# A change to a kernel

A Trainium2 kernel in Tile. Each change is traced through the code before it is run; then its result is given, and at the end why.

## The inputs

From the reference program:

~~~python
kernel_name = 'mk_adj_preln_d1_adj_256_c98efe'
def setup_inputs(seed: int = 0):
    np.random.seed(seed)
    _w = jnp.asarray
    def _rec_inputs():
        import jax
        import jax.numpy as jnp
        _gk = jax.random.key(seed)
        x = 7.22e-05 + 1 * jax.random.normal(jax.random.fold_in(_gk, 1), (32, 512, 256), jnp.float32)
        _w = (1.0 + jnp.arange(512, dtype=jnp.float32)) ** -0.5
        _w = _w / _w.mean()
        _pij = jnp.clip(0.0625 * _w[:, None] * _w[None, :], 0.0, 1.0)
        _a = jax.random.uniform(jax.random.fold_in(_gk, 2), (32, 512, 512)) < _pij
        _a = jnp.logical_or(_a, jnp.swapaxes(_a, -1, -2))
        _a = jnp.logical_or(_a, jnp.eye(512, dtype=bool))
        _af = _a.astype(jnp.float32)
        adj = _af
        return x, adj
    x, adj = _rec_inputs()
    def _L0_gnn_setup():
        import jax, jax.numpy as jnp
        import numpy as np
        from jax import lax
        DIM = 256
        EPS = 1e-05
        def _bn(h, g, b, m, v):
            scale = g / jnp.sqrt(v + EPS)
            return h * scale[None, :, None] + (b - m * scale)[None, :, None]
        def _conv1d(h, w, pad):
            return lax.conv_general_dilated(h, w, window_strides=(1,), padding=[(pad, pad)], dimension_numbers=('NCH', 'OIH', 'NCH'))
        key = jax.random.key(seed)
        ks = jax.random.split(key, 16)
        bs, n, d = (16, 2048, DIM)
        s = 0.05
        return {'x': jax.random.normal(ks[0], (bs, n, d), jnp.float32), 'mask': jnp.ones((bs, n, n), jnp.float32), 'w_se': jax.random.normal(ks[1], (3, d), jnp.float32) * s, 'b_se': jnp.zeros((3,), jnp.float32), 'conv1_w': jax.random.normal(ks[2], (d, d, 1), jnp.float32) * s, 'bn1_g': jnp.ones((d,), jnp.float32), 'bn1_b': jnp.zeros((d,), jnp.float32), 'bn1_m': jnp.zeros((d,), jnp.float32), 'bn1_v': jnp.ones((d,), jnp.float32), 'conv2_w': jax.random.normal(ks[3], (d, d, 17), jnp.float32) * s, 'bn2_g': jnp.ones((d,), jnp.float32), 'bn2_b': jnp.zeros((d,), jnp.float32), 'bn2_m': jnp.zeros((d,), jnp.float32), 'bn2_v': jnp.ones((d,), jnp.float32), 'w_msg': jax.random.normal(ks[4], (d, d), jnp.float32) * s, 'b_msg': jnp.zeros((d,), jnp.float32), 'w_ih': jax.random.normal(ks[5], (3 * d, 2 * d), jnp.float32) * s, 'b_ih': jnp.zeros((3 * d,), jnp.float32), 'w_hh': jax.random.normal(ks[6], (3 * d, d), jnp.float32) * s, 'b_hh': jnp.zeros((3 * d,), jnp.float32)}
    _L0_gnn_all = _L0_gnn_setup()
    _L0_gnn_in = {k: v for k, v in _L0_gnn_all.items() if k in ('w_se', 'b_se', 'conv1_w', 'bn1_g', 'bn1_b', 'bn1_m', 'bn1_v', 'conv2_w', 'bn2_g', 'bn2_b', 'bn2_m', 'bn2_v', 'w_msg', 'b_msg', 'w_ih', 'b_ih', 'w_hh', 'b_hh', )}
    del _L0_gnn_all
    return {
        "x": x,
        "adj": adj,
        "L0_gnn_w_se": _L0_gnn_in["w_se"],
        "L0_gnn_b_se": _L0_gnn_in["b_se"],
        "L0_gnn_conv1_w": _L0_gnn_in["conv1_w"],
        "L0_gnn_bn1_g": _L0_gnn_in["bn1_g"],
        "L0_gnn_bn1_b": _L0_gnn_in["bn1_b"],
        "L0_gnn_bn1_m": _L0_gnn_in["bn1_m"],
        "L0_gnn_bn1_v": _L0_gnn_in["bn1_v"],
        "L0_gnn_conv2_w": _L0_gnn_in["conv2_w"],
        "L0_gnn_bn2_g": _L0_gnn_in["bn2_g"],
        "L0_gnn_bn2_b": _L0_gnn_in["bn2_b"],
        "L0_gnn_bn2_m": _L0_gnn_in["bn2_m"],
        "L0_gnn_bn2_v": _L0_gnn_in["bn2_v"],
        "L0_gnn_w_msg": _L0_gnn_in["w_msg"],
        "L0_gnn_b_msg": _L0_gnn_in["b_msg"],
        "L0_gnn_w_ih": _L0_gnn_in["w_ih"],
        "L0_gnn_b_ih": _L0_gnn_in["b_ih"],
        "L0_gnn_w_hh": _L0_gnn_in["w_hh"],
        "L0_gnn_b_hh": _L0_gnn_in["b_hh"],
    }
~~~

## The kernel

This version passes the check below. Parts that the changes do not touch are left out, as marked.

~~~python
from contextlib import ExitStack
import concourse.bass as bass
import concourse.tile as tile
from concourse import mybir
from concourse.masks import make_identity
from concourse._compat import with_exitstack
F32 = mybir.dt.float32
AF = mybir.ActivationFunctionType
ALU = mybir.AluOpType
PSUM = bass.MemoryType.PSUM
P = 128
EPS = 1e-5
TAPS = 17
PAD = 8
_VECS = [
    ("bn1_g", 2), ("bn1_b", 2), ("bn1_m", 2), ("bn1_v", 2),
    ("bn2_g", 2), ("bn2_b", 2), ("bn2_m", 2), ("bn2_v", 2),
    ("b_ih", 6), ("b_hh", 6),
]
_COL = {}
_NCOL = 0
for _n, _w in _VECS:
# ... lines 23 to 25 left out
G = 4
U = 29
Q = 18
STARTS = (0, 116, 252, 388, 523, 658, 793, 928)
NG = len(STARTS) - 1
UG = max(j - i for i, j in zip(STARTS, STARTS[1:]))
PER = (STARTS[-1] - STARTS[1]) / (NG - 1) / U
TURNED = 8
LEAD = 9
LONE = 6
ORDER = (3, 0, 4, 2, 1)
GSCALE = (0.5, -0.5, -1.0 / 6.0, 1.0 / 6.0, 1.0)
# ... lines 38 to 53 left out
):
    nc = tc.nc
    B, N, D = x.shape
    NT = N // P
    ND = D // P
    NH, NZ, RV = ND * UG, 2 * ND * UG, ND * (UG + 1)
    def sizes(g):
        nu = STARTS[g + 1] - STARTS[g]
        return nu, ND * nu, 2 * ND * nu, ND * (nu + 1)
    const = ctx.enter_context(tc.tile_pool(name="const", bufs=1))
    front = ctx.enter_context(tc.tile_pool(name="front", bufs=2))
    cv = ctx.enter_context(tc.tile_pool(name="cv", bufs=1))
    dram = ctx.enter_context(tc.tile_pool(name="dram", bufs=1, space=bass.MemoryType.DRAM))
    acc = ctx.enter_context(tc.tile_pool(name="acc", bufs=3, space=PSUM))
    gps = ctx.enter_context(tc.tile_pool(name="gps", bufs=3, space=PSUM))
    first_ctx = ExitStack()
    cps = first_ctx.enter_context(tc.tile_pool(name="cps", bufs=2, space=PSUM))
    ctx.enter_context(tc.manual_schedule())
    late = None
    now = 5.0
    LAG = 0.6
    def elements(t):
        n = 1
        for k in t.shape[1:]:
            n *= k
        return n
    class Engine:
        def __init__(self, engine, fixed, each):
            self.engine, self.fixed, self.each, self.free = engine, fixed, each, 0.0
        def behind(self, other):
            self.free = max(self.free, other.free + 0.1)
        def __getattr__(self, name):
            def issue(*tiles, **more):
                size = max(elements(t) for t in tiles if hasattr(t, "shape"))
                self.free = max(self.free, now) + self.fixed + self.each * size
                getattr(self.engine, name)(*tiles, **more)
            return issue
    dve, act = Engine(nc.vector, 0.12, 0.00108), Engine(nc.scalar, 0.16, 0.0009)
    def matmul(ps, lhsT, rhs, **more):
        nonlocal now
        now += max(0.223, 0.005 + elements(ps) / 600.0)
        nc.tensor.matmul(ps, lhsT, rhs, **more)
    def turn(ps, a):
        nonlocal now
        now += 0.11
        nc.tensor.transpose(ps, a, ident)
    def keep_warm(n):
        for _ in range(n):
            nc.tensor.transpose(unused[:, :P], ident, ident)
    def matmul_sum(ps, pairs):
        for i, (lhsT, rhs) in enumerate(pairs):
            matmul(ps, lhsT, rhs, start=(i == 0), stop=(i == len(pairs) - 1))
    def bank():
        return gps.tile([P, N], F32, name="ps_g")
    LATER = []
    def later(t, f):
        LATER.append((t, f))
        LATER.sort(key=lambda e: e[0])
    def settle():
        while LATER:
            LATER.pop(0)[1]()
    STORES = []
    def store_at(t, dst, src):
        todo = [lambda: nc.gpsimd.dma_start(dst, src)]
        def run():
            if todo:
                todo.pop()()
        STORES.append(run)
        later(t, run)
    def settle_stores():
        while STORES:
            STORES.pop(0)()
    XS, HT, HB, HR, HR_AT, HG, XN, XR = {}, {}, {}, {}, {}, {}, {}, {}
    NORMS, NORM_AT = {}, {}
    ARRIVES = (0.0, 7.0, 11.0, 13.0)
    HD = {b: dram.tile([P, ND, N], F32, name=f"hd{b}") for b in range(B)}
    XD_ = {b: dram.tile([N, D], F32, name=f"xd{b}") for b in range(TURNED, B)}
    CD = {b: dram.tile([P, ND, N], F32, name=f"cd{b}") for b in range(B)}
    ND_ = {(b, d): dram.tile([P, N], F32, name=f"nd{b}_{d}") for b in range(B) for d in range(ND)}
    begun = told = 0
    def fetch(b, xs=None):
        XS[b] = front.tile([P, NT, D], F32, name="x_sb", bufs=2) if xs is None else xs
        step = NT // 2 if b == 0 else NT
        for c in range(0, NT, step):
            nc.sync.dma_start(
                XS[b][:, c : c + step], x[b].rearrange("(c p) d -> p c d", p=P)[:, c : c + step]
            )
    def load(b, xs=None):
        if b not in XS:
            fetch(b, xs)
        NORMS[b] = norm(b)
        NORM_AT[b] = max(now + 7.0, 50.0) if b >= G else ARRIVES[b]
    def load_row(b):
        if b not in HR:
            settle_stores()
            HR[b] = front.tile([P, ND, N], F32, name="hT", bufs=2)
            nc.sync.dma_start(HR[b], HD[b])
            HR_AT[b] = now + 8.0
    def load_graph(b):
        if b < B and b not in HG and begun > b:
            settle_stores()
            HG[b] = front.tile([P, ND, N], F32, name="hTg", bufs=1)
            nc.sync.dma_start(HG[b], HD[b])
    def load_gates(b):
        if b >= B or b in HB:
            return
        settle_stores()
        HB[b] = late.tile([P, ND, N], F32, name="hTb", bufs=2)
        nc.sync.dma_start(HB[b], HD[b])
    def load_conv(b):
        if b < B and b not in XC and evacuated.get(b, 1e9) <= now:
            XC[b] = late.tile([P, ND, N], F32, name="xconv", bufs=2)
            nc.sync.dma_start(XC[b], CD[b])
            XC_AT[b] = now + 7.0
    def residual(b):
        if b not in XC or b in RES or now < XC_AT[b]:
            return
        dve.tensor_tensor(XC[b], XC[b], HB[b], op=ALU.add)
        RES[b] = 1e9
        def relu():
            act.activation(XC[b], XC[b], AF.Relu)
            RES[b] = act.free + LAG
        later(dve.free + 0.3, relu)
    def load_sums(b, d):
        if b < B and (b, d) not in XN:
            settle_stores()
            XN[b, d] = late.tile([P, N], F32, name="xnb", bufs=2)
            nc.sync.dma_start(XN[b, d], ND_[b, d])
    fetch(0)
    fetch(1)
    vec = const.tile([P, _NCOL], F32)
    nc.sync.dma_start(vec, vecs)
    w1 = const.tile([P, ND, D], F32)
    nc.sync.dma_start(w1, conv1_w)
    prep_ctx = ExitStack()
    prep = prep_ctx.enter_context(tc.tile_pool(name="prep", bufs=1))
    wraw = prep.tile([P, ND, 2, 3, 3, D], F32)
    nc.gpsimd.memset(wraw[:, :, 0, 0, 0, :], 0.0)
    wflat = wraw.rearrange("p i a b c o -> p i (a b c) o")
    wmsg = const.tile([P, ND, D + 3], F32)
    bmsg = const.tile([P, D + 3], F32)
    ident = const.tile([P, P], F32)
    make_identity(nc, ident)
    mhalf = const.tile([P, 4], F32)
    nc.gpsimd.memset(mhalf, -0.5)
    def rsqrt(dst, var):
        n = dst.shape[-1]
        t = front.tile([P, 4], F32, name="veps")
        dve.tensor_scalar(t[:, :n], var, EPS, None, op0=ALU.add)
        nc.gpsimd.tensor_tensor(dst, t[:, :n], mhalf[:, :n], op=ALU.pow)
    def bn_affine(name):
        g, bb, m, v = (vec[:, _COL[f"{name}_{k}"] : _COL[f"{name}_{k}"] + ND] for k in "gbmv")
        sc = const.tile([P, ND], F32, name=f"{name}_scale")
        sh = const.tile([P, ND], F32, name=f"{name}_shift")
        rs = front.tile([P, ND], F32, name="bn_rs")
        rsqrt(rs, v)
        dve.tensor_tensor(sc, g, rs, op=ALU.mult)
        t = front.tile([P, ND], F32, name="bn_t")
        dve.tensor_tensor(t, m, sc, op=ALU.mult)
        dve.tensor_tensor(sh, bb, t, op=ALU.subtract)
        return sc, sh
    h1 = const.tile([P, Q * RV], F32)
    def input_of(g):
        return h1[:, : Q * sizes(g)[3]].rearrange("p (q i v) -> p q i v", q=Q, i=ND)
    def zeros(g):
        at = input_of(g)
        for b in range(B + 1):
            v = U * b - STARTS[g]
            if 0 <= v <= sizes(g)[0]:
                nc.gpsimd.memset(at[:, : Q if v == sizes(g)[0] else LEAD, :, v : v + 1], 0.0)
                if v > 0:
                    nc.gpsimd.memset(at[:, Q - 1 : Q, :, v - 1 : v], 0.0)
    zeros(0)
    class Graphs:
        def __init__(self):
            self.masks, self.asked = {}, 0
            self.aug = front.tile([P, NT, 5], F32, name="aug", bufs=1)
            self.augr = front.tile([P, NT, 4, 32], F32, name="augr", bufs=1)
            self.augl = front.tile([P, NT, 32], F32, name="augl", bufs=1)
            nc.gpsimd.memset(self.aug, 1.0)
            nc.gpsimd.memset(self.augr, 0.0)
            nc.gpsimd.memset(self.augl, -1.0)
            self.left = front.tile([P, P], F32, name="left", bufs=1)
            self.right = front.tile([P, N], F32, name="right", bufs=1)
        def ask(self, more):
            for k in range(self.asked, min(self.asked + more, NT * B)):
                b, c = k // NT, k % NT
                m = self.masks[b, c] = front.tile([P, N], F32, name="m_sb", bufs=4)
# ... lines 242 to 252 left out
    def norm(b):
        xs = XS[b]
        st = front.tile([P, NT, 6], F32, name="st")
        mv = front.tile([P, NT, 2], F32, name="mv")
        rstd = front.tile([P, NT], F32, name="rstd")
        shift = front.tile([P, NT], F32, name="shift")
# ... lines 259 to 266 left out
        for c0 in range(0, NT, step):
# ... lines 268 to 272 left out
            for c in range(c0, c0 + step):
                act.activation(
                    xs[:, c, :], xs[:, c, :], AF.Identity if b < TURNED else AF.Relu,
                    bias=shift[:, c : c + 1], scale=rstd[:, c : c + 1],
                )
                if c % 2:
                    yield act.free + LAG
    def norm_some(b):
        if now < NORM_AT[b]:
            return False
        NORM_AT[b] = next(NORMS[b], NORM_AT[b])
        if NORMS[b].gi_frame is None:
            del NORMS[b]
        return True
    def norm_t(b, d):
        xn = XS[b]
        if d == 0:
            settle_stores()
            HT[b] = front.tile([P, ND, N], F32, name="hT", bufs=2)
        ps = bank()
        for c in range(NT):
            turn(ps[:, c * P : (c + 1) * P], xn[:, c, d * P : (d + 1) * P])
        act.activation(HT[b][:, d, :], ps, AF.Relu)
        if d == ND - 1:
            XS.pop(b)
            store_at(act.free + 0.4, HD[b], HT[b])
    def conv1(g, b, o):
        hT = HT[b] if g == 0 else HR[b]
        v0, at = U * b - STARTS[g], input_of(g)
        first, last = max(0, -v0), min(U, sizes(g)[0] - v0)
        n0 = Q * first - LEAD if first else 0
        n1 = Q * last + LEAD if last < U else N
        ps = bank()
        matmul_sum(
            ps[:, : n1 - n0],
            [(w1[:, i, o * P : (o + 1) * P], hT[:, i, n0:n1]) for i in range(ND)],
        )
        full = N // Q if last == U else last + 1
        parts = [
            (slice(LEAD, Q), first, full - first, Q * first),
# ... lines 313 to 320 left out
        if last == U:
# ... lines 322 to 324 left out
            )
    def fives(src, n, rv, new, again=None):
        flat = src.rearrange("p q e -> p (q e)")
        def get(k, some=n):
            return src[:, k : k + 3 * some - 2 : 3, :]
        def sub(dst, a, b):
            some = n if a < 3 else n - 1
            dve.tensor_tensor(dst[:, :some, :], get(a, some), get(b, some), op=ALU.subtract)
            if a > 2:
                at = [src[:, 3 * n - 3 + b, :], flat[:, (b - 3) * rv + 1 : (b - 2) * rv + 1]]
                dve.tensor_tensor(
                    dst[:, some, :], flat[:, (a - 3) * rv + 1 : (a - 2) * rv + 1], at[b > 2],
                    op=ALU.subtract,
                )
        def less2(dst, a, b):
            dve.scalar_tensor_tensor(dst, a, -2.0, b, op0=ALU.mult, op1=ALU.add)
        d1 = new()
# ... lines 342 to 364 left out
    def phases(name, n, rv, bufs):
        t = cv.tile([P, n * RV], F32, name=name, bufs=bufs)
        return t[:, : n * rv].rearrange("p (q e) -> p q e", e=rv)
    def operands(g):
        rv = sizes(g)[3]
        h = h1[:, : Q * rv].rearrange("p (q e) -> p q e", q=Q)
        for x1 in fives(h, 6, rv, lambda: phases("x1", 6, rv, 2), again=True):
            yield None
            if x1 is not None:
                yield from fives(x1, 2, rv, lambda: phases("x2", 2, rv, 6))
    def ends(x2, rv):
        xd = phases("xd", 2, rv, 2)
        d0 = x2[:, 0, :]
        d02 = bass.AP(d0.tensor, d0.offset, [d0.ap[0], (1, 2), (1, rv)])
        dve.tensor_tensor(
            xd, d02, x2[:, 1:2, :].to_broadcast([P, 2, rv]), op=ALU.subtract
        )
        return xd
    WD = [dram.tile([P, 3, ND, D], F32, name=f"wd{n}") for n in range(25)]
    def taps_of(get, new, inplace):
        t = new()
        dve.scalar_tensor_tensor(t, get(1), 2.0, get(0), op0=ALU.mult, op1=ALU.add)
        dve.scalar_tensor_tensor(t, get(2), 4.0, t, op0=ALU.mult, op1=ALU.add)
        yield t
        yield get(0)
        yield get(2)
        t = new()
        dve.tensor_tensor(t, get(0), get(1), op=ALU.subtract)
        dve.tensor_tensor(t, t, get(2), op=ALU.add)
        yield t
        s = t if inplace else new()
        dve.scalar_tensor_tensor(s, get(1), 2.0, t, op0=ALU.mult, op1=ALU.add)
        yield s
    WS, W_AT = [], []
    def new_w():
        return cv.tile([P, 3, ND, D], F32, name="w", bufs=3)
    def weights_first():
        outer = [
            taps_of(
                lambda k, i=i: wraw[:, i, :, :, k, :],
                lambda i=i: prep.tile([P, 2, 3, D], F32, name=f"g{i}", bufs=1),
                True,
            )
            for i in range(ND)
        ]
        for j1 in ORDER:
            g = []
            for o in outer:
                g.append(next(o))
                yield 0.0
            inner = [
                taps_of(
                    lambda k, i=i: g[i][:, :, k, :],
                    lambda i=i: prep.tile([P, 2, D], F32, name=f"gg{i}", bufs=2),
                    False,
                )
                for i in range(ND)
            ]
            for j2 in ORDER:
                gg = []
                for i in range(ND):
                    gg.append(next(inner[i]))
                    yield 0.0
                yield dve.free + 0.1
                w = new_w()
                for i in range(ND):
                    act.activation(
                        w[:, :2, i, :], gg[i], AF.Copy, scale=GSCALE[j1] * GSCALE[j2]
                    )
                nc.scalar.dma_start(WD[len(WS)][:, :2], w[:, :2])
                WS.append(w)
                W_AT.append(act.free + LAG)
                yield 0.0
    def weights_again(m):
        w = new_w()
        k = slice(1, 2) if m % 25 == LONE else slice(0, 2 if m < 50 else 3)
        nc.sync.dma_start(w[:, k], WD[m % 25][:, k])
        WS.append(w)
        W_AT.append(now + 7.0)
    thirds = set()
    def third_weight(m):
        if m in thirds or m % 25 == LONE:
            return
        thirds.add(m)
        w = WS[m]
        dve.tensor_tensor(w[:, 2], w[:, 0], w[:, 1], op=ALU.add)
        later(dve.free + 0.4, lambda: nc.gpsimd.dma_start(WD[m % 25][:, 2], w[:, 2]))
        W_AT[m] = dve.free + LAG
    SUMS = []
    summed_to = 0
    sums_at = 0.0
    read = 0
    def sum_all(to=1e9):
        nonlocal summed_to
        while SUMS and summed_to < to:
            summed_to += 1
            SUMS.pop(0)[1]()
    def summed(g):
        nonlocal read
        y = None
        _, nh, nz, _ = sizes(g)
        def columns(name, **more):
            return cv.tile([P, NZ], F32, name=name, **more)[:, :nz]
        def add(dst, a, b, op=ALU.add):
            SUMS.append((sums_at, lambda: dve.tensor_tensor(dst, a, b, op=op)))
        def onto(f, z, op=ALU.add):
            SUMS.append((
                sums_at, lambda: dve.tensor_tensor(y[:, :, f], y[:, :, f], z, op=op)
            ))
        def more(dst, a, k, b, op=ALU.add):
            SUMS.append((
                sums_at, lambda: dve.scalar_tensor_tensor(dst, a, k, b, op0=ALU.mult, op1=op)
            ))
        def both(dst, ps):
            nonlocal bank_at, sums_at
            act.activation(dst.rearrange("p (h n) -> p h n", h=2), ps, AF.Copy)
            bank_at = sums_at = act.free + LAG
        for j1 in ORDER:
            got = yield
            sum_all(read)
            n3 = columns("n", bufs=2)
            both(n3, got)
            got = yield
            sum_all()
            settle()
            z = cv.tile([P, 3 * NZ], F32, name="z")[:, : 3 * nz].rearrange("p (e n) -> p e n", e=3)
            zends = z[:, 0:3:2, :]
            both(z[:, 0, :], got)
            add(z[:, 0, :], z[:, 0, :], n3)
            got = yield
            both(z[:, 2, :], got)
# ... lines 496 to 507 left out
            if j1 == 3:
                def first(z=z):
                    nonlocal y
                    y = cv.tile([P, 9 * NZ], F32, name="y")[:, : 9 * nz].rearrange("p (e f n) -> p e f n", e=3, f=3)
                    for f in range(3):
                        later(dve.free + 0.1, lambda f=f: act.activation(
                            y[:, :, f], z, AF.Copy, scale=float(1 << f)
                        ))
                SUMS.append((None, first))
            elif j1 in (0, 4):
                onto(j1 // 2, z)
            else:
                for f in range(3):
                    onto(f, z, ALU.subtract if (f, j1) == (1, 2) else ALU.add)
        SUMS.append((sums_at, lambda: EVAC.extend(
            (dve.free + 0.3, y, g, b, o) for b in batches(g) for o in range(ND)
        )))
        yield
    EVAC, PARTS = [], []
    def batches(g):
        return range(STARTS[g] // U, (STARTS[g + 1] - 1) // U + 1)
    def evacuate():
        t, y, g, b, o = EVAC[0]
        if now < t or act.free > now + 0.3 or len(PARTS) > 2 and now < PARTS[-3]:
            return False
        EVAC.pop(0)
        nu, nh, _, _ = sizes(g)
        v0 = U * b - STARTS[g]
        first, last = max(0, -v0), min(U, nu - v0)
        c = o * nu + v0 + first
        part = late.tile([P, Q * U], F32, name="part", bufs=3)[:, : Q * (last - first)]
        act.activation(
            part.rearrange("p (u h k) -> p k h u", h=2, k=9),
            y.rearrange("p e f (h n) -> p (e f) h n", h=2)[:, :, :, c : c + last - first],
            AF.Identity, bias=bn2_sh[:, o : o + 1], scale=bn2_sc[:, o : o + 1],
        )
        act.free += 0.7
        PARTS.append(act.free + 5.0)
        n0, n1 = Q * first, min(Q * last, N)
        later(act.free + 0.4, lambda: nc.gpsimd.dma_start(CD[b][:, o, n0:n1], part[:, : n1 - n0]))
        if o == ND - 1 and last == U:
            evacuated[b] = PARTS[-1]
        return True
    AHEAD = 3
    XC, XC_AT, RES, evacuated = {}, {}, {}, {}
    X2, X_AT, XD = [], [], {}
    at_product = 0
    wide = in_product = exp_waits = False
    pair = None
    freed, made, made_at, bank_at = -1, 0, 0.0, 0.0
    def all_operands():
        for g in range(NG):
            yield from operands(g)
    xs = all_operands()
    def operand_some():
# ... lines 563 to 565 left out
        if len(X2) == 25 * (made - 1) and now < made_at:
            return False
        got = next(xs)
        if got is not None:
            X2.append(got)
            X_AT.append(dve.free + LAG)
            if len(X2) % 25 == 21:
                freed = len(X2) // 25
        return True
    prepare, prepare_at = weights_first(), 26.0
    def prepare_some():
        nonlocal prepare_at
        if len(WS) >= 25 or len(WS) >= at_product + 3 or now < prepare_at:
            return False
        prepare_at = next(prepare)
        return True
    def convolution():
        nonlocal at_product, cps, wide, in_product, pair
        def product(ps, *terms, clear=(True, True)):
            for o in range(ND):
                pairs = [
                    (w[:, k, i, o * P : (o + 1) * P], t[:, at + i * (nu + 1) : at + i * (nu + 1) + nu])
                    for k, t, at in terms
                    for i in range(ND)
                ]
                for n, (lhsT, rhs) in enumerate(pairs):
                    matmul(
                        ps[:, o * nu : (o + 1) * nu], lhsT, rhs,
                        start=(n == 0 and clear[o]), stop=(n == len(pairs) - 1),
                        skip_group_check=True,
                    )
        done = None
        def hand():
            nonlocal done, in_product
            in_product = False
            if done is not None:
                got, done = done, None
                sums.send(got)
        for g in range(NG):
            sums = summed(g)
            next(sums)
            nu, nh, nz, rv = sizes(g)
            if g == 1:
                first_ctx.close()
                cps = ctx.enter_context(tc.tile_pool(name="cps2", bufs=1, space=PSUM))
                pair = cps.tile([P, 2, N], F32, name="ps_c")
                matmul(pair[:, 1, :NH], ident, h1[:, :NH], start=True, stop=True)
                wide = True
            for n in range(25):
                at_product = m = 25 * g + n
                if n == 6:
                    yield lambda: not EVAC
                while 25 <= len(WS) < min(m + 3, 25 * NG):
                    weights_again(len(WS))
                if m == 24:
                    yield lambda: len(WS) >= 25
                if late is None and len(WS) >= 25:
                    late_pools()
                yield lambda: len(X2) > m and len(WS) > m
                if 25 <= m + 1 < 50 and W_AT[m + 1] <= now:
                    third_weight(m + 1)
                for k in (m, m + 1):
                    if 25 <= k < len(X2) and k not in XD and k % 25 != LONE:
                        XD[k] = ends(X2[k], sizes(k // 25)[3])
                        X_AT[k] = dve.free + LAG
                yield max(X_AT[m], W_AT[m], bank_at if g > 0 else 0.0)
                if exp_waits:
                    yield lambda: not exp_waits
                    yield bank_at
                if 25 <= m < 50:
                    third_weight(m)
                    yield W_AT[m]
                w, x2 = WS[m], X2[m]
                if g == 0:
                    ps = cps.tile([P, N], F32, name="ps_c")[:, :nz]
                    d0, d1, d2 = (x2[:, 0, :], 0), (x2[:, 1, :], 0), (x2[:, 0, :], 1)
                    product(ps[:, :nh], *[(0, *d0)][n == LONE :], (1, *d1))
                    hand()
                    yield now
                    product(ps[:, nh:], *[(0, *d1)][n == LONE :], (1, *d2))
                else:
                    in_product = True
                    ps = pair[:, :, :nh]
                    if n == LONE:
                        for k in range(2):
                            product(ps[:, k, :], (1, x2[:, 1 - k, :], k), clear=(True, False))
                    else:
                        product(ps[:, 0, :], (2, x2[:, 1, :], 0), clear=(True, False))
                        act.activation(ps[:, 1, :], ps[:, 0, :], AF.Copy)
                        yield act.free + LAG
                        for k in range(2):
                            product(ps[:, k, :], (k, XD[m][:, k, :], 0), clear=(False, False))
                        del XD[m]
                WS[m] = X2[m] = None
                done = ps if g > 0 else ps.rearrange("p (h n) -> p h n", h=2)
                if g > 0:
                    later(now + 0.3, hand)
                at_product = m + 1
                yield now
                if g > 0:
                    yield lambda: done is None
            hand()
    def late_pools():
        nonlocal late, wih, whh
        prep_ctx.close()
        late = ctx.enter_context(tc.tile_pool(name="late", bufs=1))
        whh = late.tile([P, ND, 3 * D], F32, name="whh")
        wih = late.tile([P, 2 * ND, 3 * D], F32, name="wih")
        nc.sync.dma_start(whh, w_hh)
        nc.sync.dma_start(wih, w_ih)
    wih = whh = None
    def messages(b, msg, c):
        ps = bank()[:, : D + 3]
        matmul_sum(ps, [(HG[b][:, i, c * P : (c + 1) * P], wmsg[:, i, :]) for i in range(ND)])
        dve.tensor_tensor(msg[:, c, :], ps[:, :D], bmsg[:, :D], op=ALU.add)
        dve.tensor_tensor(gr.aug[:, c, :3], ps[:, D:], bmsg[:, D:], op=ALU.add)
        if c % 2:
            m = msg[:, c - 1 : c + 1, :]
            later(dve.free + 0.3, lambda: act.activation(m, m, AF.Relu))
    def factors():
        aug, augl = gr.aug, gr.augl
        sq = front.tile([P, NT, 3], F32, name="sq")
        dve.tensor_tensor(sq, aug[:, :, :3], aug[:, :, :3], op=ALU.mult)
        dve.tensor_reduce(aug[:, :, 4:5], sq, axis=mybir.AxisListType.X, op=ALU.add)
        dve.tensor_scalar(augl[:, :, :3], aug[:, :, :3], 2.0, None, op0=ALU.mult)
        dve.tensor_scalar(augl[:, :, 3:4], aug[:, :, 4:5], -1.0, None, op0=ALU.mult)
        dve.tensor_copy(
            gr.augr[:, :, :, :5], aug[:, :, None, :].to_broadcast([P, NT, 4, 5])
        )
    def factors_t():
        settle_stores()
        ps = bank()
        turn(ps[:, :P], gr.augl.rearrange("p c k -> p (c k)"))
        act.activation(gr.left, ps[:, :P], AF.Copy)
        ps = bank()
        for c in range(NT):
            turn(ps[:, c * P : (c + 1) * P], gr.augr[:, c].rearrange("p r k -> p (r k)"))
        act.activation(gr.right, ps, AF.Copy)
    def kernel_exp(at):
        nonlocal now, bank_at, exp_waits
        exp_waits = False
        if not wide:
            extra = acc.tile([P, N], F32, name="ps_acc")
        else:
            extra = pair[:, 1, :]
        pss = [extra, bank(), bank(), bank()]
        for c in range(NT):
            k = slice(32 * c, 32 * c + 5)
            nc.tensor.matmul(
                pss[c], gr.left[k, :], gr.right[k, :], start=True, stop=True,
                tile_position=(32 * c, 0),
            )
# ... lines 718 to 720 left out
    def masked(b, at, c):
        if (b, c) not in gr.masks:
            gr.ask(NT * b + c + 1 - gr.asked)
        if b < TURNED:
            m, ps = gr.masks.pop((b, c)), bank()
            for k in range(NT):
                turn(ps[:, k * P : (k + 1) * P], m[:, k * P : (k + 1) * P])
            part = at[:, :, c * P : (c + 1) * P]
            dve.tensor_tensor(part, ps.rearrange("p (k n) -> p k n", k=NT), part, op=ALU.mult)
            gr.ask(1)
            return
# ... lines 732 to 734 left out
    def gather(b, msg, at, d):
        ps = bank()
        matmul_sum(ps, [(msg[:, c, d * P : (d + 1) * P], at[:, c, :]) for c in range(NT)])
        sums = gr.right if d == 0 else at[:, 0, :]
        act.activation(sums, ps, AF.Copy)
        store_at(act.free + 0.4, ND_[b, d], sums)
    XB = x.rearrange("b (k i) d -> b i k d", i=32)
    OB = out.rearrange("b (k i) d -> b i k d", i=32)
    def blocks(t, rows, o):
        for g in range(P // 32):
            at = o * P + 32 * g
            nc.sync.dma_start(
                t[32 * g : 32 * g + 32, :].rearrange("i (k j) -> i k j", j=32),
                rows[:, :, at : at + 32],
            )
    def load_res(b, o):
        if b < B and (b, o) not in XR:
            XR[b, o] = late.tile([P, N], F32, name="res", bufs=2)
            blocks(XR[b, o], XB[b], o)
    def begin(b):
        nonlocal begun, turning
        if b >= TURNED:
            yield lambda: b not in NORMS
            yield NORM_AT[b]
            xs = XS.pop(b)
            nc.gpsimd.dma_start(XD_[b].rearrange("(c p) d -> p c d", p=P), xs)
            yield now + 7.0
            xb = xs.rearrange("p c d -> p (c d)").rearrange("p (o n) -> p o n", o=ND)
            for o in range(ND):
                blocks(xb[:, o, :], XD_[b].rearrange("(k i) d -> i k d", i=32), o)
            yield now + 8.0
            settle_stores()
            HT[b] = front.tile([P, ND, N], F32, name="hT", bufs=2)
            turning = True
            for o in range(ND):
                dve.transpose(HT[b][:, o, :], xb[:, o, :])
                if o < ND - 1:
                    yield dve.free
            yield dve.free + 0.4
            nc.gpsimd.dma_start(HD[b], HT[b])
            begun, turning = b + 1, False
            if b + 2 < B:
                load(b + 2)
# ... lines 778 to 781 left out
        yield NORM_AT[b]
        turning = True
        for d in range(ND):
            norm_t(b, d)
# ... lines 786 to 790 left out
    def rows(g, b):
        nonlocal made, made_at
        for o in range(ND):
            conv1(g, b, o)
            if o == ND - 1 and b == batches(g)[-1]:
                made, made_at = g + 1, act.free + LAG
            yield now
        HT.pop(b, None)
    def graph(b):
# ... lines 800 to 807 left out
        msg = front.tile([P, NT, D], F32, name="msg", bufs=1)
# ... lines 809 to 818 left out
        at = front.tile([P, NT, N], F32, name="at", bufs=1)
        if in_product:
            exp_waits = True
            yield lambda: not in_product
            yield bank_at
# ... lines 824 to 834 left out
    def gates(b):
# ... lines 836 to 840 left out
        hT = HB[b]
        x_in = []
        def cols(o, g):
            return slice(g * D + o * P, g * D + (o + 1) * P)
        def products(ps, o, g, ks, then=None, of=None, clear=True):
            sources = ((whh, 0), (wih, 0), (wih, ND))
            of = of or ks
# ... lines 848 to 861 left out
        def mix_next(r, ps_n, z, o, s):
            act.activation(
                r[:, s], ps_n[:, s], AF.Tanh,
                bias=vec[:, _COL["b_ih"] + 2 * ND + o : _COL["b_ih"] + 2 * ND + o + 1],
            )
            later(act.free + 0.3, lambda: mix_last(r, z, o, s))
        def mix_last(r, z, o, s):
            load_res(b, o)
            y = XR[b, o]
            if is_last(o):
                dve.tensor_tensor(z[:, s], z[:, s], r[:, s], op=ALU.mult)
                dve.transpose(r[:, s], z[:, s])
                dve.tensor_tensor(y[:, s], r[:, s], y[:, s], op=ALU.add)
                later(dve.free + 0.4, lambda: store(y, o, s))
                return
            t = late.tile([P, N], F32, name="o_sb")
            dve.tensor_tensor(t, hT[:, o, :], r, op=ALU.subtract)
            dve.scalar_tensor_tensor(t, z, 1.0, t, op0=ALU.add, op1=ALU.mult)
            dve.scalar_tensor_tensor(r, t, 0.5, r, op0=ALU.mult, op1=ALU.add)
            later(dve.free, lambda: leave(r, t, y, o))
        def leave(r, t, y, o):
            dve.transpose(t, r)
            dve.tensor_tensor(y, t, y, op=ALU.add)
            later(dve.free + 0.4, lambda: store(y, o, slice(0, N)))
        def is_last(o):
            return b == B - 1 and o == ND - 1
        def mix_ahead(z, o):
            load_res(b, o)
            y = XR[b, o]
            zh, turned = (late.tile([P, Q * U], F32, name="part", bufs=3)[:, :N] for _ in range(2))
            dve.scalar_tensor_tensor(zh, z, 1.0, hT[:, o, :], op0=ALU.add, op1=ALU.mult)
            dve.tensor_scalar(z, z, -0.5, 0.5, op0=ALU.mult, op1=ALU.add)
            dve.transpose(turned, zh)
            dve.scalar_tensor_tensor(y, turned, 0.5, y, op0=ALU.mult, op1=ALU.add)
        def store(y, o, s):
            for g in range(P // 32):
                at = slice(32 * g, 32 * g + 32)
                queue = nc.gpsimd if s.stop - s.start == N else nc.scalar if g % 2 else nc.sync
                queue.dma_start(
                    OB[b][:, s.start // 32 : s.stop // 32, o * P + 32 * g : o * P + 32 * g + 32],
                    y[at, s].rearrange("i (k j) -> i k j", j=32),
                )
            if s.stop == N:
                del XR[b, o]
                later(now + 12.0, lambda: load_res(b + 1, o))
        for o in range(ND):
            r = z = None
            def reset():
                nonlocal r
                settle()
                if b == 0:
                    load_res(b, o)
                r = late.tile([P, N], F32, name="r", bufs=2)
                act.activation(r, ps_r, AF.Tanh, bias=brz[:, o : o + 1], scale=0.5)
            def hidden_half(ps_h, s=slice(0, N)):
                act.activation(
                    ps_h[:, s], ps_h[:, s], AF.Identity, bias=bn[:, o : o + 1], scale=0.5
                )
            halves = []
            hidden_at = 0.0
            def reset_hidden():
                nonlocal hidden_at
                while halves:
                    ps, s = halves.pop(0)
                    dve.scalar_tensor_tensor(
                        ps[:, s], r[:, s], 1.0, ps[:, s], op0=ALU.add, op1=ALU.mult
                    )
                    hidden_at = dve.free + 0.3
            def reset_later(ps_h, s=slice(0, N)):
                halves.append((ps_h, s))
                later(act.free + 0.3, reset_hidden)
            def update():
                nonlocal z
                z = late.tile([P, N], F32, name="z")
                act.activation(
                    z, ps_z, AF.Tanh, bias=brz[:, ND + o : ND + o + 1], scale=0.5
                )
            def mix(ps_n, s=slice(0, N)):
                later(now + 0.3, lambda r=r, z=z, o=o: mix_next(r, ps_n, z, o, s))
            ps_r = acc.tile([P, N], F32, name="ps_acc")
            ps_h = None
            yield from products(ps_r, o, 0, (0,), of=(0, 2))
            if o == 0:
                ps_h = acc.tile([P, N], F32, name="ps_acc")
# ... lines 946 to 957 left out
            if ps_h is None and not is_last(o):
                ps_h = acc.tile([P, N], F32, name="ps_acc")
# ... lines 960 to 962 left out
            else:
                parts = []
                for s in (slice(0, N - P), slice(N - P, N)):
                    ps = acc.tile([P, N], F32, name="ps_acc")
# ... lines 967 to 975 left out
            ps_z = acc.tile([P, N], F32, name="ps_acc")
# ... lines 977 to 1000 left out
    def sum_some():
        if not SUMS:
            return False
        if EVAC if SUMS[0][0] is None else SUMS[0][0] > max(now, dve.free) + 0.1:
            return False
        sum_all(summed_to + 1)
        return True
    def norm_ahead():
        for b in list(NORMS)[:2]:
            if (b < G or told >= b - 3) and norm_some(b):
                return True
        return False
    def background():
        nonlocal turn_of
        if norm_ahead():
            return True
        near = at_product + 2
        first = [(len(WS), prepare_some), (len(X2), operand_some)]
        for n, some in sorted(first, key=lambda e: e[0]):
            if n < near and some():
                return True
        if sum_some():
            return True
        for m in range(max(25, at_product), min(len(WS), 50)):
            if m not in thirds and m % 25 != LONE and W_AT[m] <= now:
                third_weight(m)
                return True
        for _ in range(3):
            turn_of += 1
            if (operand_some, norm_ahead, prepare_some)[turn_of % 3]():
                return True
        return False
    def fill():
        while LATER and LATER[0][0] <= now:
            LATER.pop(0)[1]()
        if EVAC:
            evacuate()
        while dve.free < now + 1.5 and background():
            pass
    def all_graphs():
        for b in range(B):
            yield from graph(b)
    def all_begins():
        for b in range(G, B):
            yield lambda: b in XS and not rows_wait
            yield from begin(b)
    rows_wait = turning = False
    def all_rows():
        nonlocal rows_wait
# ... lines 1050 to 1053 left out
        for g in range(1, NG):
            for b in batches(g):
# ... lines 1056 to 1058 left out
                if b == batches(g)[0]:
                    zeros(g)
                rows_wait = True
                load_row(b)
                if b + 1 in batches(g) and b + 1 < begun:
# ... lines 1064 to 1066 left out
                del HR[b]
                rows_wait = b + 1 in HR
    def all_gates():
        yield lambda: late is not None
        for b in range(B):
            yield from gates(b)
# ... lines 1073 to 1082 left out
    unused, waits = acc.tile([P, N], F32, name="ps_acc"), 0
# ... lines 1084 to 1090 left out
    bn2_sc, bn2_sh = bn_affine("bn2")
    brz = const.tile([P, 2 * ND], F32)
# ... lines 1093 to 1097 left out
    bn = const.tile([P, ND], F32)
# ... lines 1099 to 1103 left out
    spare = cv.tile([P, 9 * NZ], F32, name="y")
    for b in (2, 3):
        at = (b - 2) * NT * D
# ... lines 1107 to 1115 left out
    while streams:
        names = [k for k in streams if hold[k] is None or hold[k]()]
        able = [k for k in names if ready[k] <= now]
        if not able:
            now += 0.25
            assert now < 1e4
            waits += 1
            if waits > 2 and not HB:
                keep_warm(2)
            fill()
# ... lines 1126 to 1141 left out
_OUT = ((32, 512, 256), "float32")
_L = "L0_gnn_"
def _rows(a):
    import numpy as _np
    a = _np.asarray(a)
    return _np.ascontiguousarray(a.reshape((-1, P) + a.shape[1:]).swapaxes(0, 1))
def kernel(**inputs):
# ... lines 1149 to 1170 left out
    for name, a in sent.items():
        a = _np.ascontiguousarray(a)
        arrays[f"in_{name}_dram"] = a
        args.append(nc.dram_tensor(f"in_{name}_dram", a.shape, _mybir.dt.from_np(a.dtype), kind="ExternalInput").ap())
    shape, dtype = _OUT
    args.append(nc.dram_tensor("out_0_dram", shape, _mybir.dt.from_np(_np.dtype(dtype)), kind="ExternalOutput").ap())
# ... lines 1177 to 1181 left out
~~~

## The check

Each version is built for the chip and then run in the instruction-level simulator with its race detector on. The run must end, and the outputs must be finite and agree with the reference within bounds. A version can fail by a data race, a semaphore race, a deadlock, NaN or inf, wrong values, a read of memory that it has not written, or a refusal by the build. The simulator fills memory that was never written with NaN and refuses most reads of bytes that still belong to an earlier tile. Tile gives a tile its slot at its first write; tiles of one tag take their slots in the order in which the code first writes them, while other ready work may be reordered; a deadlock over slots is found when the kernel is built. The race detector takes semaphore waits and drains, with what follows from them, as order. Queue order serves between TensorE's matmuls and transposes, except in the row-tile case below; on another engine it does not order a compute instruction's write after an earlier compute instruction's read, whatever the distance. It also counts as data races, when nothing orders them, two engines on one PSUM bank and 32-partition quadrant, reads included; two matmuls from different row tiles of one tiling mode into one bank and quadrant; and two Pool instructions in which different Q7 cores both read or both write the same 16 partitions, the cores being counted from each operand's start partition. A wait on an engine's compute instruction covers its earlier compute instructions. Most reads of SBUF or PSUM bytes last written under another tensor's name are refused, padding included.

## Change 1, to the kernel above

~~~diff
--- before.py
+++ after.py
@@ -146,7 +146,7 @@
     def load_row(b):
         if b not in HR:
             settle_stores()
-            HR[b] = front.tile([P, ND, N], F32, name="hT", bufs=2)
+            HR[b] = front.tile([P, ND, N], F32, name="hR", bufs=2)
             nc.sync.dma_start(HR[b], HD[b])
             HR_AT[b] = now + 8.0
     def load_graph(b):
@@ -288,7 +288,10 @@
         xn = XS[b]
         if d == 0:
             settle_stores()
-            HT[b] = front.tile([P, ND, N], F32, name="hT", bufs=2)
+            HT[b] = (
+                front.tile([P, ND, N], F32, name="hR", bufs=2) if b < G
+                else front.tile([P, ND, N], F32, name="hT", bufs=1)
+            )
         ps = bank()
         for c in range(NT):
             turn(ps[:, c * P : (c + 1) * P], xn[:, c, d * P : (d + 1) * P])
@@ -397,7 +400,9 @@
         yield s
     WS, W_AT = [], []
     def new_w():
-        return cv.tile([P, 3, ND, D], F32, name="w", bufs=3)
+        return [cv.tile([P, 2, ND, D], F32, name="w", bufs=3), None]
+    def new_third():
+        return cv.tile([P, ND, D], F32, name="w3", bufs=2)
     def weights_first():
         outer = [
             taps_of(
@@ -429,26 +434,34 @@
                 w = new_w()
                 for i in range(ND):
                     act.activation(
-                        w[:, :2, i, :], gg[i], AF.Copy, scale=GSCALE[j1] * GSCALE[j2]
+                        w[0][:, :, i, :], gg[i], AF.Copy, scale=GSCALE[j1] * GSCALE[j2]
                     )
-                nc.scalar.dma_start(WD[len(WS)][:, :2], w[:, :2])
+                nc.scalar.dma_start(WD[len(WS)][:, :2], w[0])
                 WS.append(w)
                 W_AT.append(act.free + LAG)
                 yield 0.0
     def weights_again(m):
         w = new_w()
-        k = slice(1, 2) if m % 25 == LONE else slice(0, 2 if m < 50 else 3)
-        nc.sync.dma_start(w[:, k], WD[m % 25][:, k])
+        if m % 25 == LONE:
+            nc.sync.dma_start(w[0][:, 1], WD[m % 25][:, 1])
+        else:
+            nc.sync.dma_start(w[0], WD[m % 25][:, :2])
         WS.append(w)
         W_AT.append(now + 7.0)
+    def third_again(m):
+        if 50 <= m < len(WS) and WS[m][1] is None and m % 25 != LONE:
+            WS[m][1] = new_third()
+            nc.sync.dma_start(WS[m][1], WD[m % 25][:, 2])
+            W_AT[m] = max(W_AT[m], now + 7.0)
     thirds = set()
     def third_weight(m):
         if m in thirds or m % 25 == LONE:
             return
         thirds.add(m)
         w = WS[m]
-        dve.tensor_tensor(w[:, 2], w[:, 0], w[:, 1], op=ALU.add)
-        later(dve.free + 0.4, lambda: nc.gpsimd.dma_start(WD[m % 25][:, 2], w[:, 2]))
+        w[1] = new_third()
+        dve.tensor_tensor(w[1], w[0][:, 0], w[0][:, 1], op=ALU.add)
+        later(dve.free + 0.4, lambda: nc.gpsimd.dma_start(WD[m % 25][:, 2], w[1]))
         W_AT[m] = dve.free + LAG
     SUMS = []
     summed_to = 0
@@ -477,8 +490,15 @@
             ))
         def both(dst, ps):
             nonlocal bank_at, sums_at
-            act.activation(dst.rearrange("p (h n) -> p h n", h=2), ps, AF.Copy)
-            bank_at = sums_at = act.free + LAG
+            if len(ps) == 1:
+                act.activation(dst, ps[0], AF.Copy)
+            else:
+                for k, half in enumerate(ps):
+                    n = half.shape[-1]
+                    act.activation(dst[:, k * n : (k + 1) * n], half, AF.Copy)
+                    if k == 0:
+                        bank_at = act.free + LAG
+            sums_at = act.free + LAG
         for j1 in ORDER:
             got = yield
             sum_all(read)
@@ -528,17 +548,32 @@
         return range(STARTS[g] // U, (STARTS[g + 1] - 1) // U + 1)
     def evacuate():
         t, y, g, b, o = EVAC[0]
-        if now < t or act.free > now + 0.3 or len(PARTS) > 2 and now < PARTS[-3]:
+        if now < t or act.free > now + 0.3 or len(PARTS) > 1 and now < PARTS[-2]:
             return False
         EVAC.pop(0)
         nu, nh, _, _ = sizes(g)
         v0 = U * b - STARTS[g]
         first, last = max(0, -v0), min(U, nu - v0)
         c = o * nu + v0 + first
-        part = late.tile([P, Q * U], F32, name="part", bufs=3)[:, : Q * (last - first)]
+        ys = y.rearrange("p e f (h n) -> p (e f) h n", h=2)
+        if g == 0 and b < 2:
+            if o == 0:
+                XC[b] = late.tile([P, ND, N], F32, name="xconv", bufs=2)
+            full = N // Q
+            for dst, src in (
+                (XC[b][:, o, : Q * full].rearrange("p (u h k) -> p k h u", h=2, k=9), ys[:, :, :, c : c + full]),
+                (XC[b][:, o, Q * full :], ys[:, : N - Q * full, 0, c + full]),
+            ):
+                act.activation(
+                    dst, src, AF.Identity, bias=bn2_sh[:, o : o + 1], scale=bn2_sc[:, o : o + 1]
+                )
+            if o == ND - 1:
+                evacuated[b] = XC_AT[b] = act.free + 0.7 + LAG
+            return True
+        part = late.tile([P, Q * U], F32, name="part", bufs=2)[:, : Q * (last - first)]
         act.activation(
             part.rearrange("p (u h k) -> p k h u", h=2, k=9),
-            y.rearrange("p e f (h n) -> p (e f) h n", h=2)[:, :, :, c : c + last - first],
+            ys[:, :, :, c : c + last - first],
             AF.Identity, bias=bn2_sh[:, o : o + 1], scale=bn2_sc[:, o : o + 1],
         )
         act.free += 0.7
@@ -584,7 +619,7 @@
         def product(ps, *terms, clear=(True, True)):
             for o in range(ND):
                 pairs = [
-                    (w[:, k, i, o * P : (o + 1) * P], t[:, at + i * (nu + 1) : at + i * (nu + 1) + nu])
+                    ((w[1] if k == 2 else w[0][:, k])[:, i, o * P : (o + 1) * P], t[:, at + i * (nu + 1) : at + i * (nu + 1) + nu])
                     for k, t, at in terms
                     for i in range(ND)
                 ]
@@ -608,8 +643,8 @@
             if g == 1:
                 first_ctx.close()
                 cps = ctx.enter_context(tc.tile_pool(name="cps2", bufs=1, space=PSUM))
-                pair = cps.tile([P, 2, N], F32, name="ps_c")
-                matmul(pair[:, 1, :NH], ident, h1[:, :NH], start=True, stop=True)
+                pair = [cps.tile([P, N], F32, name=f"ps_c{k}") for k in range(2)]
+                matmul(pair[1][:, :NH], ident, h1[:, :NH], start=True, stop=True)
                 wide = True
             for n in range(25):
                 at_product = m = 25 * g + n
@@ -617,6 +652,8 @@
                     yield lambda: not EVAC
                 while 25 <= len(WS) < min(m + 3, 25 * NG):
                     weights_again(len(WS))
+                third_again(m)
+                third_again(m + 1)
                 if m == 24:
                     yield lambda: len(WS) >= 25
                 if late is None and len(WS) >= 25:
@@ -645,19 +682,19 @@
                     product(ps[:, nh:], *[(0, *d1)][n == LONE :], (1, *d2))
                 else:
                     in_product = True
-                    ps = pair[:, :, :nh]
+                    ps = [bank_[:, :nh] for bank_ in pair]
                     if n == LONE:
                         for k in range(2):
-                            product(ps[:, k, :], (1, x2[:, 1 - k, :], k), clear=(True, False))
+                            product(ps[k], (1, x2[:, 1 - k, :], k), clear=(True, False))
                     else:
-                        product(ps[:, 0, :], (2, x2[:, 1, :], 0), clear=(True, False))
-                        act.activation(ps[:, 1, :], ps[:, 0, :], AF.Copy)
+                        product(ps[0], (2, x2[:, 1, :], 0), clear=(True, False))
+                        act.activation(ps[1], ps[0], AF.Copy)
                         yield act.free + LAG
                         for k in range(2):
-                            product(ps[:, k, :], (k, XD[m][:, k, :], 0), clear=(False, False))
+                            product(ps[k], (k, XD[m][:, k, :], 0), clear=(False, False))
                         del XD[m]
                 WS[m] = X2[m] = None
-                done = ps if g > 0 else ps.rearrange("p (h n) -> p h n", h=2)
+                done = ps if g > 0 else [ps]
                 if g > 0:
                     later(now + 0.3, hand)
                 at_product = m + 1
@@ -707,7 +744,7 @@
         if not wide:
             extra = acc.tile([P, N], F32, name="ps_acc")
         else:
-            extra = pair[:, 1, :]
+            extra = pair[1]
         pss = [extra, bank(), bank(), bank()]
         for c in range(NT):
             k = slice(32 * c, 32 * c + 5)
@@ -764,7 +801,7 @@
                 blocks(xb[:, o, :], XD_[b].rearrange("(k i) d -> i k d", i=32), o)
             yield now + 8.0
             settle_stores()
-            HT[b] = front.tile([P, ND, N], F32, name="hT", bufs=2)
+            HT[b] = front.tile([P, ND, N], F32, name="hT", bufs=1)
             turning = True
             for o in range(ND):
                 dve.transpose(HT[b][:, o, :], xb[:, o, :])
@@ -888,7 +925,7 @@
         def mix_ahead(z, o):
             load_res(b, o)
             y = XR[b, o]
-            zh, turned = (late.tile([P, Q * U], F32, name="part", bufs=3)[:, :N] for _ in range(2))
+            zh, turned = (late.tile([P, Q * U], F32, name="part", bufs=2)[:, :N] for _ in range(2))
             dve.scalar_tensor_tensor(zh, z, 1.0, hT[:, o, :], op0=ALU.add, op1=ALU.mult)
             dve.tensor_scalar(z, z, -0.5, 0.5, op0=ALU.mult, op1=ALU.add)
             dve.transpose(turned, zh)
@@ -1021,7 +1058,7 @@
                 return True
         if sum_some():
             return True
-        for m in range(max(25, at_product), min(len(WS), 50)):
+        for m in range(max(25, at_product), min(len(WS), 50, at_product + 2)):
             if m not in thirds and m % 25 != LONE and W_AT[m] <= now:
                 third_weight(m)
                 return True
~~~

### Trace

1. Hunks, in order.
- `load_row`: tag `hR`, 2 slots. `norm_t`: `hR` for b < 4, else `hT` with 1 slot. `begin`: `hT`, 1 slot.
- `new_w`: list of a `[P, 2, ND, D]` tile and a third part from tag `w3`, 2 slots. `weights_first`, `weights_again`, `third_weight` follow; `third_again` is new.
- `both`: takes a list of PSUM halves and sets `bank_at` after the first.
- `evacuate`: graphs 0 and 1 of group 0 go straight into `XC[b]`; tag `part` falls to 2 slots.
- `product`: new weight indexing. `pair`: two one-bank tiles `ps_c0`, `ps_c1`.
- `kernel_exp`: `pair[1]`. `mix_ahead`: 2 `part` slots. `background`: thirds at most one product ahead.

2. Do `hR` and `hT` slots come free? STARTS[1] = 116 = 4·29, so group 0 holds graphs 0 to 3, whose tiles use `hR` two at a time as `hT` did. Group 1 starts at graph 4. `HR[4]` reuses a slot of group 0 whose reads are the conv1 matmuls of `rows(0, b)`. For b ≥ 4, conv1 reads `HR[b]`, not `HT[b]`; the only reader of `HT[b]` is its store to `HD[b]`. `settle_stores()` stands before each new `HT[b]`, and `begin` issues its store at once. One slot therefore waits only for a store already in the program. The rows scheduler is partly left out, but its `del HR[b]` is printed. No cycle.

3. Weight shapes. `w[0][:, :, i, :]` is [P, 2, 256], as is `gg[i]`. `weights_again` fills both parts, or only part 1 for LONE = 6, where the product uses only k = 1. `(w[1] if k == 2 else w[0][:, k])[:, i, ...]` gives [128, 128] both ways. For 25 ≤ m < 50, `third_weight(m)` writes `w[1]` from both loaded parts before the product. Every byte has a writer.

4. Can two `w3` slots be too few? First trip: at m = 24 or 25, thirds 25 and 26 are made; third 27 needs `at_product` ≥ 26, so product 25 is already issued. Its store to DRAM is due at `dve.free + 0.4`, while the product waits for `dve.free + LAG` (0.6). `fill` issues due entries, and `settle()` in `summed` flushes them. Slot 25 therefore has its product and store in the program before third 27. The new `at_product + 2` bound in `background` keeps this.

5. Middle trip: at m = 49 `third_again(50)` takes the slot of 48, whose product is issued. If third 49 were late, the order would be 48, 50, 49; then 49 waits for 48, and 51 is asked for only at m = 50, after product 49. A slot is free at each point. No third 56 is made, since 56 % 25 is LONE. Last trip: m + 1 = 175 fails `m < len(WS)`. The load reads `WD[m % 25][:, 2]`, stored 25 products earlier under Tile's tracked dependency.

6. Does the split of `pair` keep the accumulation bits? The non-LONE path copies `ps[0]` to `ps[1]` on ScalarE and then runs matmuls with no start. The Trainium skill's PSUM page says ScalarE writes leave the bits alone, and a matmul adds only where a bit is set. `matmul(pair[1][:, :NH], ident, ...)` sets 272 columns at first; groups use 272 or 270. At LONE, `clear=(True, False)` clears the bank, then both o ranges write and set 2·nu columns. `kernel_exp` writes all 512 columns with start, which sets them all. The seed is always added to.

7. Banks: acc 3, gps 3, two of cps or cps2, total 8. Each new tile is 2 KiB, one bank. `both` reads two banks on ScalarE; no instruction spans them. Setting `bank_at` after the first half only moves the modelled time: both copies are already in program order, so Tile makes a later write of `pair[1]` wait. In group 0 `bank_at` stays unset there, but `convolution` uses it only for g > 0, and the same tracking covers other uses.

8. Direct evacuation. N // Q = 28, 28·18 = 504. The first destination is [P, 9, 2, 28], the source `ys[:, :, :, c : c + 28]` is the same. The tail writes 504 to 511 from `ys[:, :8, 0, c + 28]`, being unit 28, h = 0, k = 0..7. These are the same elements that `part` sent for `n1 = 512`. All of `XC[b]` is written over o = 0, 1. `CD[0]` and `CD[1]` stay unwritten, but `load_conv` skips a graph in `XC`. The `late` pool exists, since it opens by m = 24 and group 0's sums end after that.

9. Between o = 0 and o = 1, `XC[b]` exists while `XC_AT[b]` does not; `residual(b)` called then would raise KeyError at `now < XC_AT[b]`. Who calls it then? The calls are in lines left out, in or around `gates`. Open, not shown to occur.

10. `XC` slots: graphs 0 and 1 take both; graph 2 needs graph 0's released. The loading calls are left out; the printed code showed two slots before as well.

11. `part` with 2 slots: a third evacuation waits for `now >= PARTS[-2]`, which is `act.free + 5.0`, and its store is due at `act.free + 0.4`, popped by `fill` before `evacuate`. The n == 6 wait for `not EVAC` only gets longer. `mix_ahead` holds `zh` and `turned`, exactly two, both written and read in a row on VectorE.

12. Space, in bytes per partition. front: +4096. cv: w 18432 to 12288, w3 +4096, net −2048. late: −2088, but prep shares that region: wraw 36864, g 12288, gg 8192 = 57344; late printed is 55376 now and 57464 before, so the shared peak falls by 120. Net growth is about 1928. Printed tiles: const about 25570, front about 50750, cv 77536, prep 57344, sum about 211200 against about 212992. It fits by about 1 KB once each slot is padded to 32 bytes; tiles in left-out lines of `summed` and elsewhere cannot be added.

13. Weighing. No data race or slot cycle follows from the printed lines. The remaining risks are the `XC_AT` gap and the tight SBUF total, both resting on unseen lines, and both would stop the build. The riskiest new access is the ScalarE-seeded `pair[1]` accumulation, closed by the `ident` matmul and by LONE's start. The forecast is a pass.

Verdict before the run: it passes the check (chance of passing: 70 in 100).

### Result

The version passed the check.

## Why change 1 passed

A near version deadlocked:

~~~text
DeadlockException: Deadlock detected!
Tile w3_5755 (needed by I-5756, InstDMACopy from kernel.py::450) is waiting for a slot of tag 'w3' (without tag= or offset=, a tile's tag is its name) of pool 'cv' (bufs=2); all of that tag's slots are held by w3_5620, w3_5691.
If the tiles on a line above must be live at the same time, raise bufs= for their tag or give some of them another tag.
  line 1210, in kernel: with _tile.TileContext(nc) as tc:
~~~

From that version to this one:

~~~diff
--- before.py
+++ after.py
@@ -446,10 +446,12 @@
             nc.sync.dma_start(w[0][:, 1], WD[m % 25][:, 1])
         else:
-            if m >= 50:
-                w[1] = new_third()
-                nc.sync.dma_start(w[1], WD[m % 25][:, 2])
             nc.sync.dma_start(w[0], WD[m % 25][:, :2])
         WS.append(w)
         W_AT.append(now + 7.0)
+    def third_again(m):
+        if 50 <= m < len(WS) and WS[m][1] is None and m % 25 != LONE:
+            WS[m][1] = new_third()
+            nc.sync.dma_start(WS[m][1], WD[m % 25][:, 2])
+            W_AT[m] = max(W_AT[m], now + 7.0)
     thirds = set()
     def third_weight(m):
@@ -651,4 +653,6 @@
                 while 25 <= len(WS) < min(m + 3, 25 * NG):
                     weights_again(len(WS))
+                third_again(m)
+                third_again(m + 1)
                 if m == 24:
                     yield lambda: len(WS) >= 25
~~~

The tight place is tag `w3`: two slots, claimed in the order the code first writes the tiles. A third part must live until product m has read it, so of the parts not yet read at most two, m and m + 1, may be claimed before product m.

The passing version calls `third_again(m)` and `third_again(m + 1)` before product m, when product m − 1 is already issued. At m = 50 that means tiles 50 and 51; tile 49 has had its last read. For m < 50 the bound `at_product + 2` in `background` does the same for `third_weight`.

In the near version the claim sat in `weights_again`, whose loop runs until `len(WS)` is `m + 3`. It therefore claimed tile m + 2 before product m: at m = 48, tile 50, while 48, and 49 once `third_weight` has made it, still wait for their products, three for two slots. Tile m's release needs product m, which the code writes after the claim.

The message agrees: an `InstDMACopy` needs `w3_5755` while `w3_5620` and `w3_5691` hold both slots. They are likely the third parts of 48 and 49, with the load of 50 waiting at m = 48; the message does not give product numbers. The slot count and order come from the code, the refusal from the message.

On a chip. No chip run of this version is shown, and a pass in the simulator leaves that open.

The trace in hindsight. The forecast was right. Steps 4 and 5 decided it: they count two live `w3` tiles and note that "51 is asked for only at m = 50", which is what the near version broke. Step 13 names the seeded `pair[1]` as riskiest and mentions `w3` only through "slot cycle".

Step 5 is false in "stored 25 products earlier": `third_weight` stores only for products 25 to 49, so product 174 reads the part stored at 49, 125 products earlier. 25 holds only for products 50 to 74. Step 2 names only the conv1 matmuls as reads of a group 0 tile; its store to `HD[b]` in `norm_t` reads it too, and `settle_stores()` in `load_row` puts that store into the program first.

The result settles the SBUF total of step 12 and, for this schedule, the `XC_AT` gap of step 9. Steps 9, 10 and 12 leaned on left-out lines and said so.

To carry over. When part of a prefetched tile moves to its own tag with fewer slots, count the tiles claimed before the product that frees the oldest, using the prefetch loop's real distance; under `manual_schedule`, where a waiting load holds everything written after it on its engine, a loop reaching m + 2 needs three slots if the product needs any of that work.
